# A change to a kernel

A Trainium2 kernel in Tile for eight cores. Each change is traced through the code before it is run; then its result is given, and at the end why.

## The inputs

From the reference program:

~~~python
kernel_name = 'mk_seq_preln_d1_jaxref_r8_d914cf'
_drawn_inputs = setup_float32
def setup_float32(seed: int=0):
    np.random.seed(seed)
    _w = jnp.asarray
    def _L0_attn_setup():
        import jax, jax.numpy as jnp
        import numpy as np
        N_HEADS = 16
        HEAD_DIM = 64
        DIM = 128
        BATCH = 2
        SEQ = 256
        key = jax.random.key(0)
        ks = jax.random.split(key, 6)
        hd = N_HEADS * HEAD_DIM
        scale_in = 1.0 / np.sqrt(DIM)
        scale_out = 1.0 / np.sqrt(hd)
        return {'x': jax.random.normal(ks[0], (BATCH, SEQ, DIM), dtype=jnp.float32), 'Wq': jax.random.normal(ks[1], (DIM, hd), dtype=jnp.float32) * scale_in, 'Wk': jax.random.normal(ks[2], (DIM, hd), dtype=jnp.float32) * scale_in, 'Wv': jax.random.normal(ks[3], (DIM, hd), dtype=jnp.float32) * scale_in, 'Wo': jax.random.normal(ks[4], (hd, DIM), dtype=jnp.float32) * scale_out, 'bo': jnp.zeros((DIM,), dtype=jnp.float32)}
    _L0_attn_in = _L0_attn_setup()
    def _L0_ffn_setup():
        import jax, jax.numpy as jnp
        import numpy as np
        NUM_EXPERTS = 160
        TOP_K = 8
        ROUTED_SCALE = 2.5
        HIDDEN = 128
        INTER = 64
        key = jax.random.key(0)
        ks = jax.random.split(key, 7)
        B, S = (1, 256)
        return {'hidden_states': jax.random.normal(ks[0], (B, S, HIDDEN), dtype=jnp.float32), 'router_w': jax.random.normal(ks[1], (NUM_EXPERTS, HIDDEN), dtype=jnp.float32) * 0.02, 'expert_bias': jnp.zeros((NUM_EXPERTS,), dtype=jnp.float32), 'w_gate': jax.random.normal(ks[2], (NUM_EXPERTS, INTER, HIDDEN), dtype=jnp.float32) * 0.02, 'w_down': jax.random.normal(ks[3], (NUM_EXPERTS, HIDDEN, INTER), dtype=jnp.float32) * 0.02, 'w_gate_shared': jax.random.normal(ks[4], (INTER, HIDDEN), dtype=jnp.float32) * 0.02, 'w_down_shared': jax.random.normal(ks[5], (HIDDEN, INTER), dtype=jnp.float32) * 0.02}
    _L0_ffn_in = _L0_ffn_setup()
    _d = {'L0_attn_x': _L0_attn_in['x'], 'L0_attn_Wq': _L0_attn_in['Wq'], 'L0_attn_Wk': _L0_attn_in['Wk'], 'L0_attn_Wv': _L0_attn_in['Wv'], 'L0_attn_Wo': _L0_attn_in['Wo'], 'L0_attn_bo': _L0_attn_in['bo'], 'L0_ffn_router_w': _L0_ffn_in['router_w'], 'L0_ffn_expert_bias': _L0_ffn_in['expert_bias'], 'L0_ffn_w_gate': _L0_ffn_in['w_gate'], 'L0_ffn_w_down': _L0_ffn_in['w_down'], 'L0_ffn_w_gate_shared': _L0_ffn_in['w_gate_shared'], 'L0_ffn_w_down_shared': _L0_ffn_in['w_down_shared']}
    _x0 = _d['L0_attn_x']
    _d['L0_attn_x'] = jax.random.normal(jax.random.fold_in(jax.random.key(0), 1), (16, 256, 128), dtype=_x0.dtype)
    del _x0
    return _d
def setup_float32(seed=0):
    import zlib
    import numpy as np
    out = dict(_drawn_inputs(seed))
    spreads = {'L0_attn_bo': (0.0, 0.1), 'L0_ffn_expert_bias': (0.0, 0.578)}
    factors = {'L0_ffn_router_w': 3.685,
     'L0_ffn_w_gate': 3.522,
     'L0_ffn_w_down': 3.508,
     'L0_ffn_w_gate_shared': 3.117,
     'L0_ffn_w_down_shared': 3.07}
    for name, (base, spread) in spreads.items():
        noise = np.random.default_rng([zlib.crc32(name.encode()), seed]).standard_normal(out[name].shape)
        drawn = base * np.exp(spread * noise) if base else spread * noise
        out[name] = jnp.asarray(drawn.astype(out[name].dtype))
    for name, factor in factors.items():
        out[name] = (out[name] * factor).astype(out[name].dtype)
    return out
def setup_inputs():
    return {k: jnp.asarray(v).astype(jnp.bfloat16) for k, v in setup_float32(0).items()}
~~~

## The kernel

This version passes the check below. Lines that stand in the diff are not repeated here, as marked.

~~~python
# ... lines 1 to 3 stand in the diff
BF = mybir.dt.bfloat16
F32 = mybir.dt.float32
# ... lines 6 to 11 stand in the diff
        "L0_attn_x": (MESH, None, None),
        "L0_ffn_w_gate": (MESH, None, None),
        "L0_ffn_w_down": (MESH, None, None),
    }
def kernel(tc, ins, outs):
    nc = tc.nc
    x_in = ins["L0_attn_x"]
    out = outs[0]
    NT, NB, H, D, E, NP = 4, 2, 16, 64, 160, 8
    groups = [list(range(8))]
    from contextlib import ExitStack
    ctx = ExitStack()
    with ctx:
# ... lines 25 to 51 stand in the diff
        rw_b = const.tile([32, 128], BF, name="rw_b")
        nc.sync.dma_start(out=rw_a[:], in_=ins["L0_ffn_router_w"][0:128, :])
        nc.sync.dma_start(out=rw_b[:], in_=ins["L0_ffn_router_w"][128:160, :])
        wo = const.tile([128, 8, 128], BF, name="wo")
        nc.sync.dma_start(out=wo[:], in_=ins["L0_attn_Wo"][:, :].rearrange("(k p) d -> p k d", p=128))
        wgs = const.tile([64, 128], BF, name="wgs")
        wds = const.tile([128, 64], BF, name="wds")
        nc.sync.dma_start(out=wgs[:], in_=ins["L0_ffn_w_gate_shared"][:, :])
        nc.sync.dma_start(out=wds[:], in_=ins["L0_ffn_w_down_shared"][:, :])
        eb_b = const.tile([128, E], BF, name="eb_b")
        nc.sync.dma_start(out=eb_b[:], in_=ins["L0_ffn_expert_bias"][:].partition_broadcast(128))
# ... lines 63 to 90 stand in the diff
                    scalar2=rs[:, i : i + 1],
# ... lines 92 to 300 stand in the diff
~~~

## The check

Each version is built for the chip and then run in the instruction-level simulator with its race detector on. The run must end, and the outputs must be finite and agree with the reference within bounds. A version can fail by a data race, a semaphore race, a deadlock, NaN or inf, wrong values, a read of memory that it has not written, or a refusal by the build. The simulator fills memory that was never written with NaN and refuses most reads of bytes that still belong to an earlier tile. Tile gives a tile its slot at its first write; tiles of one tag take their slots in the order in which the code first writes them, while other ready work may be reordered; a deadlock over slots is found when the kernel is built.

## Change 1, to the kernel above

~~~diff
--- before.py
+++ after.py
@@ -1,3 +1,4 @@
+import re
 import concourse.bass as bass
 from concourse import mybir
 from concourse.masks import make_identity
@@ -6,6 +7,23 @@
 ACTF = mybir.ActivationFunctionType
 ALU = mybir.AluOpType
 AX = mybir.AxisListType
+ORDER = """
+xT0 xTc0 xT1 q02 xTc1 k00 q02e k03 k10 k00e k03e q01 k10e k01 q01e q03 k01e q00 q03e k02 A1 k02e q00e v10 A3 E1 v10e v01 k13 wg1 v01e E3 q11
+A7 k13e wg0 wg1e q11e A4 v00 E7 wg0e wd1 wd0 v00e E4 k12 A2 wd0e B1 E2 wd1e A6 B4 N1 q12 E6 N4 A0 q13 q12e v31 E0 A5 k12e v11 q13e v31e B0
+v11e A14 N0 v20 E5 v30 v20e B3 B2 v30e N3 B6 A15 E14 N2 sw N6 T0 E15 swc A11 B7 T0e E11 B5 k11 N7 O0 k11e v21 A10 X0 v21e A13 N5 q10 E10 B11
+La0 T1 N11 E13 B14 A9 q10e B10 E9 Lb0 A12 T1e R0 E12 Rc0 A8 N14 L0 O1 Lg0 E8 N10 B9 G0 Ka0 Th0 B12 Pb0 N9 G1 U0 Kb0 B8 X1 B13 N12 C0 La1 S10
+N13 Ss0 gt0 G2 U1 C0e S20 B15 N8 U2 G3 N15 T2 U3 Lb1 gs0 G4 T2e R1 T3 U4 Rc1 G5 Sx0 T3e L1 S11 G6 U5 Lg1 O3 Ka1 U6 O2 M0 G7 X3 Ss1 X2 Th1 M1
+G8 Pb1 U7 S21 La2 D0 Sx1 D1 U8 M2 G9 La3 gt1 D2 U9 Kb1 gs1 G10 M3 C1 U10 G11 Lb3 C1e D3 U11 M4 G12 Lb2 R3 D4 M5 U12 G13 Rc3 M6 L3 R2 G14 U13
+Rc2 M7 L2 D5 U14 Lg2 D6 Lg3 M8 D7 Th2 Th3 Ka2 D8 Pb3 Pb2 M9 S13 gt2 G15 Ss3 gs2 G16 U15 M10 D9 Ka3 S12 U16 S23 D10 Sx3 G17 M11 Ss2 gt3 G18
+Kb3 U17 M12 S22 C3 gs3 U18 D11 C3e G19 M13 G20 U19 F0 D12 M14 D13 U20 Sx2 M15 G21 D14 Kb2 U21 M16 C2 M17 D15 C2e G22 D16 M18 U22 G23 M19 D17
+U23 G24 D18 U24 G25 D19 U25 G26 F1 M20 U26 G27 D20 M21 U27 G28 M22 D21 U28 G29 M23 D22 U29 M24 G30 D23 M25 U30 G31 M26 D24 U31 G32 M27 D25
+U32 G33 M28 D26 U33 G34 M29 D27 U34 G35 M30 D28 U35 D29 M31 G36 F2 M32 G37 U36 D30 D31 U37 M33 D32 M34 D33 M35 G38 G39 M36 U38 D34 D35 U39
+M37 D36 M38 D37 M39 D38 D39 F3
+"""
+ENG = dict(p.split(":") for p in """
+q00e:D k00e:A q01e:D k01e:A q02e:A k02e:A q03e:D k03e:D v00e:D v01e:D v10e:D v11e:A q10e:D k10e:A q11e:D k11e:D q12e:D k12e:D q13e:A k13e:D
+v20e:D v21e:A v30e:A v31e:D wg0e:D wd0e:D wg1e:A wd1e:D T0e:D C0e:D T1e:D C1e:D T2e:D C2e:D T3e:D C3e:D
+""".split())
 MESH = ("core_a", "core_b", "hbm")
 def input_shard_spec():
     return {
@@ -25,27 +43,25 @@
         const = ctx.enter_context(tc.tile_pool(name="const", bufs=1))
         work = ctx.enter_context(tc.tile_pool(name="work", bufs=2))
         pexp = ctx.enter_context(tc.tile_pool(name="pexp", bufs=5))
-        cbp = ctx.enter_context(tc.tile_pool(name="cbp", bufs=11))
-        moe = ctx.enter_context(tc.tile_pool(name="moe", bufs=4))
+        cbp = ctx.enter_context(tc.tile_pool(name="cbp", bufs=12))
+        moe = ctx.enter_context(tc.tile_pool(name="moe", bufs=3))
         dram = ctx.enter_context(tc.tile_pool(name="dram", bufs=1, space=bass.MemoryType.DRAM))
-        ps2 = ctx.enter_context(tc.tile_pool(name="ps2", bufs=3, space=bass.MemoryType.PSUM))
-        ps1 = ctx.enter_context(tc.tile_pool(name="ps1", bufs=2, space=bass.MemoryType.PSUM))
+        ps2 = ctx.enter_context(tc.tile_pool(name="ps2", bufs=2, space=bass.MemoryType.PSUM))
+        ps1 = ctx.enter_context(tc.tile_pool(name="ps1", bufs=4, space=bass.MemoryType.PSUM))
         x_sb = const.tile([128, NT, 128], BF, name="x_sb")
         nc.sync.dma_start(
             out=x_sb[:].rearrange("p (b t) d -> p b (t d)", b=2), in_=x_in[:, :, :].rearrange("b (p t) d -> p b (t d)", t=2)
         )
-        wg_n = const.tile([128, 10, 128], BF, name="wg_n")
-        nc.scalar.dma_start(
-            out=wg_n[:], in_=ins["L0_ffn_w_gate"][:, :, :].rearrange("(k a) i h -> (a i) k h", a=2)
-        )
-        wd_n = const.tile([128, 20, 64], BF, name="wd_n")
-        nc.sync.dma_start(out=wd_n[:], in_=ins["L0_ffn_w_down"][:, :, :].rearrange("e h i -> h e i"))
         wq = const.tile([128, 1024], BF, name="wq")
         wk = const.tile([128, 1024], BF, name="wk")
         wv = const.tile([128, 1024], BF, name="wv")
         nc.scalar.dma_start(out=wq[:], in_=ins["L0_attn_Wq"][:, :])
         nc.sync.dma_start(out=wk[:], in_=ins["L0_attn_Wk"][:, :])
         nc.scalar.dma_start(out=wv[:], in_=ins["L0_attn_Wv"][:, :])
+        wg_n = const.tile([128, 10, 128], BF, name="wg_n")
+        nc.sync.dma_start(out=wg_n[:], in_=ins["L0_ffn_w_gate"][:, :, :].rearrange("e i h -> (e i) h").rearrange("(p f) h -> p f h", f=10))
+        wd_n = const.tile([128, 20, 64], BF, name="wd_n")
+        nc.sync.dma_start(out=wd_n[:], in_=ins["L0_ffn_w_down"][:, :, :].rearrange("e h i -> h e i"))
         bo_b = const.tile([128, 128], BF, name="bo_b")
         nc.sync.dma_start(out=bo_b[:], in_=ins["L0_attn_bo"][:].partition_broadcast(128))
         rw_a = const.tile([128, 128], BF, name="rw_a")
@@ -63,28 +79,42 @@
         ident = const.tile([128, 128], BF, name="ident")
         make_identity(nc, ident[:])
         mhalf = const.tile([128, NT], F32, name="mhalf")
-        nc.vector.memset(mhalf[:], -0.5)
         warm = const.tile([128, 512], BF, name="warm")
-        nc.vector.memset(warm[:], 0.0)
-        va = const.tile([128, NT, H, 65], BF, name="va")
+        va = [[const.tile([128, 8, 65], BF, name=f"va{t}{h}") for h in range(2)] for t in range(NT)]
         wgsT = const.tile([128, 128], BF, name="wgsT")
         wdsT = const.tile([128, 128], BF, name="wdsT")
-        pwarm = ps2.tile([128, 2, 512], F32, name="pwarm", tag="two")
-        for i in range(10):
-            nc.tensor.matmul(pwarm[:, 0, :], lhsT=warm[:, 0:128], rhs=warm[:], start=True, stop=True)
-        def layernorm(src, dst, n):
-            st = work.tile([128, n, 6], F32, name="ln_st")
-            mv = work.tile([128, n, 2], F32, name="ln_mv")
+        xn = const.tile([128, NT, 128], BF, name="xn")
+        xnT = [const.tile([128, 256], BF, name=f"xnT{b}") for b in range(NB)]
+        wmine = [const.tile([128, 10, 128], BF, name=f"wmine{h}") for h in range(2)]
+        wallg = const.tile([128, 8, 1280], BF, name="wallg")
+        walld = const.tile([128, 8, 1280], BF, name="walld")
+        qT = [[const.tile([128, 2, 256], BF, name=f"qT{b}{h}") for h in range(4)] for b in range(NB)]
+        kT = [[const.tile([128, 2, 256], BF, name=f"kT{b}{h}") for h in range(4)] for b in range(NB)]
+        xb = [const.tile([128, 128], F32, name=f"xb{g}") for g in range(NT)]
+        rwT = const.tile([128, E], BF, name="rwT")
+        x1 = [const.tile([128, 128], F32, name=f"x1{g}") for g in range(NT)]
+        gs = [const.tile([128, 1], F32, name=f"gs{g}") for g in range(NT)]
+        x2T = [const.tile([128, 128], BF, name=f"x2T{g}") for g in range(NT)]
+        rcs = const.tile([128, NT, H], F32, name="rcs")
+        ob = [const.tile([128, 2, 128], BF, name=f"ob{b}") for b in range(NB)]
+        oall = [const.tile([128, 8, 256], BF, name=f"oall{b}") for b in range(NB)]
+        cbq = []
+        st = {}
+        def ln_stats(src, n):
+            stt = work.tile([128, n, 6], F32, name="ln_st", tag="ln_st")
+            mv = work.tile([128, n, 2], F32, name="ln_mv", tag="ln_mv")
             for i in range(n):
-                nc.vector.bn_stats(out=st[:, i, :], in_=src[:, i, :])
+                nc.vector.bn_stats(out=stt[:, i, :], in_=src[:, i, :])
             for i in range(n):
-                nc.vector.bn_aggr(out=mv[:, i, :], in_=st[:, i, :])
-            rs = work.tile([128, n], F32, name="ln_rs")
-            ve = work.tile([128, n], F32, name="ln_ve")
+                nc.vector.bn_aggr(out=mv[:, i, :], in_=stt[:, i, :])
+            ve = work.tile([128, n], F32, name="ln_ve", tag="ln_ve")
             nc.vector.tensor_scalar_add(ve[:], mv[:, :, 1], 1e-5)
+            rs = work.tile([128, n], F32, name="ln_rs", tag="ln_rs")
             nc.gpsimd.tensor_tensor(out=rs[:], in0=ve[:], in1=mhalf[:, 0:n], op=ALU.pow)
+            return mv, rs
+        def ln_apply(src, dst, n, mv, rs, eng=nc.vector):
             for i in range(n):
-                nc.vector.tensor_scalar(
+                eng.tensor_scalar(
                     out=dst[:, i, :],
                     in0=src[:, i, :],
                     scalar1=mv[:, i, 0:1],
@@ -92,209 +122,280 @@
                     op0=ALU.subtract,
                     op1=ALU.mult,
                 )
-        xn = const.tile([128, NT, 128], BF, name="xn")
-        layernorm(x_sb, xn, NT)
-        xnT = const.tile([128, 512], BF, name="xnT")
-        pt = ps1.tile([128, 512], BF, name="pt", tag="one")
-        for i in range(NT):
-            nc.tensor.transpose(pt[:, i * 128 : (i + 1) * 128], xn[:, i, :], ident[:])
-        nc.vector.tensor_copy(xnT[:], pt[:])
-        wmine = const.tile([128, 2, 10, 128], BF, name="wmine")
-        wflat = wmine[:].rearrange("p s k f -> p (s k) f")
-        for k0, k1 in ((0, 8), (8, 10), (10, 18), (18, 20)):
-            pw = ps1.tile([128, 8, 128], BF, name="pw", tag="one")
-            for k in range(k0, k1):
-                src = wg_n[:, k, :] if k < 10 else wd_n[:, 2 * (k - 10) : 2 * (k - 10) + 2, :].rearrange("p a i -> p (a i)")
-                nc.tensor.transpose(pw[:, k - k0, :], src, ident[:])
-            nc.scalar.copy(wflat[:, k0:k1, :], pw[:, 0 : k1 - k0, :])
-        wall = const.tile([128, 8, 2 * 10 * 128], BF, name="wall")
-        mine2 = wmine[:].rearrange("p s k f -> p (s k f)")
-        with tc.collective(replica_groups=groups, shared_outs=[wall[:]], sems=1) as cc:
-            (recv,) = cc.sems
-            inc = cc.remote_dma_broadcast_einops(wall[:], mine2, remote_sem=recv, repeat="R p f -> S p R f")
-            cc.wait_inc(recv, inc, acquire=[wall[:]])
-        def wgT(t):
-            r, k = divmod(t, 10)
-            return wall[:, r, k * 128 : (k + 1) * 128]
-        def wdT(t):
-            r, k = divmod(t, 10)
-            return wall[:, r, 1280 + k * 128 : 1280 + (k + 1) * 128]
-        qT = const.tile([128, NP, 512], BF, name="qT")
-        kT = const.tile([128, NP, 512], BF, name="kT")
-        for g in range(4):
-            for w, dst, eng in ((wq, qT, "a"), (wk, kT, "v")):
-                ps = ps2.tile([128, 2, 512], F32, name="qk", tag="two")
-                for j in range(2):
-                    p = 2 * g + j
-                    nc.tensor.matmul(ps[:, j, :], lhsT=w[:, p * 128 : (p + 1) * 128], rhs=xnT[:], start=True, stop=True)
-                if eng == "a":
-                    nc.scalar.copy(dst[:, 2 * g : 2 * g + 2, :], ps[:])
-                else:
-                    nc.vector.tensor_copy(dst[:, 2 * g : 2 * g + 2, :], ps[:])
-        nc.vector.memset(va[:, :, :, 64:65], 1.0)
-        for t in range(NT):
-            ps = ps2.tile([128, 2, 512], F32, name="vv", tag="two")
+        def evac(n, dst, src):
+            if ENG[n] == "A":
+                nc.scalar.copy(dst, src)
+            else:
+                nc.vector.tensor_copy(dst, src)
+        def xT(b):
+            pt = st["xT", b] = ps1.tile([128, 256], BF, name="pt", tag="one")
+            for i in range(2):
+                nc.tensor.transpose(pt[:, i * 128 : (i + 1) * 128], xn[:, 2 * b + i, :], ident[:])
+        def xTc(b):
+            nc.vector.tensor_copy(xnT[b][:], st.pop(("xT", b))[:])
+        def q(b, u, w=wq, key="q"):
+            ps = st[key, b, u] = ps1.tile([128, 2, 256], F32, name="qk", tag="one")
             for j in range(2):
-                nc.tensor.matmul(
-                    ps[:, j, :], lhsT=xnT[:, t * 128 : (t + 1) * 128], rhs=wv[:, j * 512 : (j + 1) * 512], start=True, stop=True
-                )
-            if t % 2 == 0:
-                nc.scalar.copy(va[:, t, :, 0:64], ps[:].rearrange("p a (h d) -> p (a h) d", d=64))
-            else:
-                nc.vector.tensor_copy(va[:, t, :, 0:64], ps[:].rearrange("p a (h d) -> p (a h) d", d=64))
-        xb = const.tile([128, NT, 128], F32, name="xb")
-        for i in range(NT):
-            nc.vector.tensor_tensor(out=xb[:, i, :], in0=x_sb[:, i, :], in1=bo_b[:], op=ALU.add)
-        rwT = const.tile([128, E], BF, name="rwT")
-        def small_weights():
+                p = 2 * u + j
+                nc.tensor.matmul(ps[:, j, :], lhsT=w[:, p * 128 : (p + 1) * 128], rhs=xnT[b][:], start=True, stop=True)
+        def k(b, u):
+            q(b, u, wk, "k")
+        def qe(b, u):
+            evac(f"q{b}{u}e", qT[b][u][:], st.pop(("q", b, u))[:])
+        def ke(b, u):
+            evac(f"k{b}{u}e", kT[b][u][:], st.pop(("k", b, u))[:])
+        def v(t, h):
+            ps = st["v", t, h] = ps1.tile([128, 512], F32, name="vv", tag="one")
+            tt = t % 2 * 128
+            nc.tensor.matmul(ps[:], lhsT=xnT[t // 2][:, tt : tt + 128], rhs=wv[:, h * 512 : (h + 1) * 512], start=True, stop=True)
+        def ve(t, h):
+            evac(f"v{t}{h}e", va[t][h][:, :, 0:64], st.pop(("v", t, h))[:].rearrange("p (h d) -> p h d", d=64))
+        def wg(h):
+            pw = st["wg", h] = ps1.tile([128, 5, 128], BF, name="pw", tag="one")
+            for i in range(5):
+                nc.tensor.transpose(pw[:, i, :], wg_n[:, 5 * h + i, :], ident[:])
+        def wd(h):
+            pw = st["wd", h] = ps1.tile([128, 5, 128], BF, name="pw", tag="one")
+            for i in range(5):
+                t = 5 * h + i
+                nc.tensor.transpose(pw[:, i, :], wd_n[:, 2 * t : 2 * t + 2, :].rearrange("p a i -> p (a i)"), ident[:])
+        def wge(h):
+            view = wmine[0][:].rearrange("p k f -> p (k f)").rearrange("p (q f) -> p f q", f=10)
+            evac(f"wg{h}e", view[:, 5 * h : 5 * h + 5, :], st.pop(("wg", h))[:])
+            gather("g")
+        def wde(h):
+            evac(f"wd{h}e", wmine[1][:, 5 * h : 5 * h + 5, :], st.pop(("wd", h))[:])
+            gather("d")
+        def gather(which):
+            st["n", which] = st.get(("n", which), 0) + 1
+            for i, (w, dst) in enumerate((("g", wallg), ("d", walld))):
+                if st.get(("n", w)) == 2 and (w == "g" or st.get(("n", "g")) == 3):
+                    st["n", w] = 3
+                    with tc.collective(replica_groups=groups, shared_outs=[dst[:]], sems=1) as cc:
+                        (recv,) = cc.sems
+                        inc = cc.remote_dma_broadcast_einops(
+                            dst[:], wmine[i][:].rearrange("p k f -> p (k f)"), remote_sem=recv, repeat="R p f -> S p R f"
+                        )
+                        cc.wait_inc(recv, inc, acquire=[dst[:]])
+        def sw():
             pr = ps1.tile([128, E], BF, name="pr", tag="one")
             nc.tensor.transpose(pr[:, 0:128], rw_a[:], ident[:])
             nc.tensor.transpose(pr[:, 128:160], rw_b[:], ident[0:32, 0:32])
-            nc.vector.tensor_copy(rwT[:], pr[:])
-            nc.vector.memset(wgsT[:], 0.0)
-            nc.vector.memset(wdsT[:], 0.0)
             pg = ps1.tile([128, 2, 128], BF, name="pg", tag="one")
             nc.tensor.transpose(pg[:, 0, 0:64], wgs[:], ident[0:64, 0:64])
             nc.tensor.transpose(pg[0:64, 1, :], wds[:], ident[:])
+            st["sw"] = pr, pg
+        def swc():
+            pr, pg = st.pop("sw")
+            nc.vector.tensor_copy(rwT[:], pr[:])
             nc.vector.tensor_copy(wgsT[:, 0:64], pg[:, 0, 0:64])
             nc.vector.tensor_copy(wdsT[0:64, :], pg[0:64, 1, :])
-        x1 = const.tile([128, NT, 128], F32, name="x1")
-        x2T = [const.tile([128, 256], BF, name=f"x2T{b}") for b in range(NB)]
-        cb = [[None] * 10 for b in range(NB)]
-        rcs = const.tile([128, NT, H], F32, name="rcs")
-        def attention(b):
-            cs = slice(b * 256, (b + 1) * 256)
-            at = work.tile([128, 2, 1024], BF, name="a_sb", tag="a_sb", bufs=1)
-            for g in range(4):
-                pT = []
+        def A(n):
+            g, u = divmod(n, 4)
+            b, it = divmod(g, 2)
+            ps = st["A", n] = ps2.tile([128, 2, 512], F32, name="s_ji", tag="two")
+            for pp in range(2):
                 for jt in range(2):
-                    ps = ps2.tile([128, 2, 512], F32, name="s_ji", tag="two")
-                    for pp in range(2):
-                        p = 2 * g + pp
-                        for o in range(2):
-                            r = slice(64 * o, 64 * o + 64)
-                            nc.tensor.matmul(
-                                ps[:, o, pp * 256 : (pp + 1) * 256],
-                                lhsT=kT[r, p, b * 256 + jt * 128 : b * 256 + jt * 128 + 128],
-                                rhs=qT[r, p, cs],
-                                start=True,
-                                stop=True,
-                            )
-                    e = pexp.tile([128, 2, 512], BF, name="pT", tag="pT")
-                    nc.scalar.activation(e[:], ps[:], ACTF.Exp, scale=0.125)
-                    pT.append(e)
-                for it in range(2):
-                    po = ps1.tile([128, 4, 65], F32, name="po", tag="one")
-                    for c in range(4):
-                        pp, o = divmod(c, 2)
-                        h = 4 * g + c
-                        for jt in range(2):
-                            nc.tensor.matmul(
-                                po[:, c, :],
-                                lhsT=pT[jt][:, o, pp * 256 + it * 128 : pp * 256 + it * 128 + 128],
-                                rhs=va[:, 2 * b + jt, h, :],
-                                start=(jt == 0),
-                                stop=(jt == 1),
-                            )
-                    rc = rcs[:, 2 * b + it, 4 * g : 4 * g + 4].unsqueeze(2)
-                    nc.vector.reciprocal(rc, po[:, :, 64:65])
-                    nc.vector.tensor_tensor(
-                        out=at[:, it, g * 256 : (g + 1) * 256].rearrange("p (c d) -> p c d", d=64),
-                        in0=po[:, :, 0:64],
-                        in1=rc.to_broadcast([128, 4, 64]),
-                        op=ALU.mult,
+                    for o in range(2):
+                        r = slice(64 * o, 64 * o + 64)
+                        c0 = (2 * pp + jt) * 128
+                        nc.tensor.matmul(
+                            ps[:, o, c0 : c0 + 128],
+                            lhsT=kT[b][u][r, pp, jt * 128 : jt * 128 + 128],
+                            rhs=qT[b][u][r, pp, it * 128 : it * 128 + 128],
+                            start=True,
+                            stop=True,
+                        )
+        def E_(n):
+            e = st["E", n] = pexp.tile([128, 2, 512], BF, name="pT", tag="pT")
+            nc.scalar.activation(e[:], st.pop(("A", n))[:], ACTF.Exp, scale=0.125)
+        def B(n):
+            g, u = divmod(n, 4)
+            b, it = divmod(g, 2)
+            e = st.pop(("E", n))
+            po = st["B", n] = ps1.tile([128, 4, 65], F32, name="po", tag="one")
+            for c in range(4):
+                pp, o = divmod(c, 2)
+                h = 4 * u + c
+                for jt in range(2):
+                    c0 = (2 * pp + jt) * 128
+                    nc.tensor.matmul(
+                        po[:, c, :],
+                        lhsT=e[:, o, c0 : c0 + 128],
+                        rhs=va[2 * b + jt][h // 8][:, h % 8, :],
+                        start=(jt == 0),
+                        stop=(jt == 1),
                     )
-            for it in range(2):
-                aT = work.tile([128, 8, 128], BF, name="aT", tag="aT")
-                pa = ps1.tile([128, 8, 128], BF, name="pa", tag="one")
-                for k in range(8):
-                    nc.tensor.transpose(pa[:, k, :], at[:, it, k * 128 : (k + 1) * 128], ident[:])
-                nc.vector.tensor_copy(aT[:], pa[:])
-                pw_ = ps1.tile([128, 128], F32, name="pwo", tag="one")
-                for k in range(8):
-                    nc.tensor.matmul(pw_[:], lhsT=aT[:, k, :], rhs=wo[:, k, :], start=(k == 0), stop=(k == 7))
-                nc.vector.tensor_tensor(out=x1[:, 2 * b + it, :], in0=pw_[:], in1=xb[:, 2 * b + it, :], op=ALU.add)
-        def router(b):
-            x2 = work.tile([128, 2, 128], BF, name="x2", tag="x2", bufs=2)
-            layernorm(x1[:, 2 * b : 2 * b + 2, :], x2, 2)
-            pt2 = ps1.tile([128, 256], BF, name="pt2", tag="one")
-            for it in range(2):
-                nc.tensor.transpose(pt2[:, it * 128 : (it + 1) * 128], x2[:, it, :], ident[:])
-            nc.vector.tensor_copy(x2T[b][:], pt2[:])
-            pl = ps1.tile([128, 2, E], F32, name="pl", tag="one")
-            for it in range(2):
-                nc.tensor.matmul(pl[:, it, :], lhsT=x2T[b][:, it * 128 : (it + 1) * 128], rhs=rwT[:], start=True, stop=True)
-            lg = work.tile([128, 2, E], F32, name="lg", tag="lg")
-            nc.vector.tensor_tensor(out=lg[:], in0=pl[:], in1=eb_b[:].unsqueeze(1).to_broadcast([128, 2, E]), op=ALU.add)
-            pb = work.tile([128, 2, E], F32, name="pb", tag="pb")
-            nc.scalar.activation(pb[:], lg[:], ACTF.Tanh, scale=0.5)
-            nc.vector.tensor_scalar(out=pb[:], in0=pb[:], scalar1=0.5, scalar2=0.5, op0=ALU.mult, op1=ALU.add)
-            t8 = work.tile([128, 2, 8], F32, name="t8", tag="t8")
-            rep = work.tile([128, 2, E], F32, name="rep", tag="rep")
-            for it in range(2):
-                nc.vector.max(out=t8[:, it, :], in_=pb[:, it, :])
-                nc.vector.match_replace(out=rep[:, it, :], in_to_replace=t8[:, it, :], in_values=pb[:, it, :], imm_value=-1.0)
-            ssum = work.tile([128, 2], F32, name="ssum", tag="ssum")
-            nc.vector.tensor_reduce(out=ssum[:], in_=t8[:], op=ALU.add, axis=AX.X)
-            nc.vector.tensor_scalar(out=ssum[:], in0=ssum[:], scalar1=1e-9, scalar2=0.4, op0=ALU.add, op1=ALU.mult)
-            nc.vector.reciprocal(ssum[:], ssum[:])
-            nc.vector.scalar_tensor_tensor(out=rep[:], in0=rep[:], scalar=0.0, in1=pb[:], op0=ALU.is_lt, op1=ALU.mult)
-            cw = work.tile([128, 2, E], BF, name="cw", tag="cw")
-            nc.vector.tensor_tensor(out=cw[:], in0=rep[:], in1=ssum[:].unsqueeze(2).to_broadcast([128, 2, E]), op=ALU.mult)
-            pc = ps1.tile([80, 2, 256], BF, name="pc", tag="one")
-            for it in range(2):
-                for a in range(2):
-                    nc.tensor.transpose(
-                        pc[:, a, it * 128 : (it + 1) * 128], cw[:, it, :].rearrange("p (k a) -> p a k", a=2)[:, a, :], ident[:]
-                    )
-            cT = work.tile([80, 2, 256], BF, name="cT", tag="cT", bufs=2)
-            nc.vector.tensor_copy(cT[:], pc[:])
-            cd = dram.tile([2, 80, 256], BF, name=f"cd{b}")
-            nc.sync.dma_start(out=cd[:, :, :].rearrange("a k t -> k a t"), in_=cT[:])
-            for q in range(10):
-                cbt = cbp.tile([128, 8, 256], BF, name="cbt", tag="cbt")
-                src = cd[:, q * 8 : (q + 1) * 8, :].rearrange("a k t -> a (k t)").unsqueeze(1).to_broadcast([2, 64, 2048])
+        def N(n):
+            g, u = divmod(n, 4)
+            if ("at", g) not in st:
+                st["at", g] = work.tile([128, 1024], BF, name="a_sb", tag="a_sb", bufs=4)
+            po = st.pop(("B", n))
+            rc = rcs[:, g, 4 * u : 4 * u + 4].unsqueeze(2)
+            nc.vector.reciprocal(rc, po[:, :, 64:65])
+            nc.vector.tensor_tensor(
+                out=st["at", g][:, u * 256 : (u + 1) * 256].rearrange("p (c d) -> p c d", d=64),
+                in0=po[:, :, 0:64],
+                in1=rc.to_broadcast([128, 4, 64]),
+                op=ALU.mult,
+            )
+        def T(g):
+            pa = st["T", g] = ps1.tile([128, 8, 128], BF, name="pa", tag="one")
+            at = st.pop(("at", g))
+            for i in range(8):
+                nc.tensor.transpose(pa[:, i, :], at[:, i * 128 : (i + 1) * 128], ident[:])
+        def Te(g):
+            st["aT", g] = work.tile([128, 8, 128], BF, name="aT", tag="aT")
+            evac(f"T{g}e", st["aT", g][:], st.pop(("T", g))[:])
+        def O(g):
+            aT = st.pop(("aT", g))
+            pw_ = st["O", g] = ps1.tile([128, 128], F32, name="pwo", tag="one")
+            for i in range(8):
+                nc.tensor.matmul(pw_[:], lhsT=aT[:, i, :], rhs=wo[:, i, :], start=(i == 0), stop=(i == 7))
+        def X(g):
+            nc.vector.tensor_tensor(out=x1[g][:], in0=st.pop(("O", g))[:], in1=xb[g][:], op=ALU.add)
+        def La(g):
+            st["ln", g] = ln_stats(x1[g][:].unsqueeze(1), 1)
+        def Lb(g):
+            x2 = st["x2", g] = work.tile([128, 1, 128], BF, name="x2", tag="x2")
+            ln_apply(x1[g][:].unsqueeze(1), x2, 1, *st.pop(("ln", g)))
+        def R(g):
+            pt = st["R", g] = ps1.tile([128, 128], BF, name="pt2", tag="one")
+            nc.tensor.transpose(pt[:], st.pop(("x2", g))[:, 0, :], ident[:])
+        def Rc(g):
+            nc.vector.tensor_copy(x2T[g][:], st.pop(("R", g))[:])
+        def L(g):
+            pl = st["L", g] = ps1.tile([128, E], F32, name="pl", tag="one")
+            nc.tensor.matmul(pl[:], lhsT=x2T[g][:], rhs=rwT[:], start=True, stop=True)
+        def Lg(g):
+            lg = st["lg", g] = work.tile([128, E], F32, name="lg", tag="lg")
+            nc.vector.tensor_tensor(out=lg[:], in0=st.pop(("L", g))[:], in1=eb_b[:], op=ALU.add)
+        def Th(g):
+            th = st["th", g] = work.tile([128, E], F32, name="th", tag="th")
+            nc.scalar.activation(th[:], st["lg", g][:], ACTF.Tanh, scale=0.5)
+        def Pb(g):
+            pb = st["pb", g] = work.tile([128, E], F32, name="pb", tag="pb")
+            nc.scalar.activation(pb[:], st.pop(("th", g))[:], ACTF.Copy, scale=0.5, bias=0.5)
+        def Ka(g):
+            lg = st["lg", g]
+            t8 = st["t8", g] = work.tile([128, 8], F32, name="t8", tag="t8")
+            nc.vector.max(out=t8[:], in_=lg[:])
+            rep = st["rep", g] = work.tile([128, E], F32, name="rep", tag="rep")
+            nc.vector.match_replace(out=rep[:], in_to_replace=t8[:], in_values=lg[:], imm_value=-3.0e38)
+        def Kb(g):
+            cw = st["cw", g] = work.tile([128, E], BF, name="cw", tag="cw")
+            nc.vector.scalar_tensor_tensor(
+                out=cw[:], in0=st.pop(("rep", g))[:], scalar=-2.9e38, in1=st.pop(("pb", g))[:], op0=ALU.is_lt, op1=ALU.mult
+            )
+        def gt(g):
+            t = st["gt", g] = work.tile([128, 8], F32, name="gtt", tag="gtt")
+            nc.scalar.activation(t[:], st["t8", g][:], ACTF.Tanh, scale=0.5)
+        def gs_(g):
+            t = st.pop(("gt", g))
+            nc.vector.tensor_scalar(out=t[:], in0=t[:], scalar1=0.5, scalar2=0.5, op0=ALU.mult, op1=ALU.add)
+            nc.vector.tensor_reduce(out=gs[g][:], in_=t[:], op=ALU.add, axis=AX.X)
+            nc.vector.tensor_scalar(out=gs[g][:], in0=gs[g][:], scalar1=1e-9, scalar2=0.4, op0=ALU.add, op1=ALU.mult)
+            nc.vector.reciprocal(gs[g][:], gs[g][:])
+        def C(g):
+            cw = st.pop(("cw", g))[:].rearrange("p (q k a) -> p k q a", k=8, a=2)
+            pc = st["C", g] = ps1.tile([20, 8, 128], BF, name="pc", tag="one")
+            for i in range(8):
+                nc.tensor.transpose(pc[:, i, :], cw[:, i], ident[:])
+        def Ce(g):
+            crow = work.tile([20, 8, 128], BF, name="crow", tag="crow")
+            evac(f"C{g}e", crow[:], st.pop(("C", g))[:])
+            pos["pend"] += [(crow, qq) for qq in range(10)]
+            spread()
+        def spread():
+            while pos["pend"] and len(cbq) - pos["m"] < 12:
+                crow, qq = pos["pend"].pop(0)
+                cbt = cbp.tile([128, 8, 128], BF, name="cbt", tag="cbt")
+                src = crow[2 * qq : 2 * qq + 2, :, :].rearrange("a k t -> a (k t)").unsqueeze(1).to_broadcast([2, 64, 1024])
                 nc.sync.dma_start(out=cbt[:].rearrange("p k t -> p (k t)"), in_=src)
-                cb[b][q] = cbt
-        ob = const.tile([128, NT, 128], BF, name="ob")
-        oall = const.tile([128, NB, 8, 256], BF, name="oall")
-        def moe_layer(b):
-            acc = ps1.tile([128, 2, 128], F32, name="acc", tag="one")
-            chunks = [[80]] + [list(range(c, c + 4)) for c in range(0, 80, 4)]
-            for ci, ch in enumerate(chunks):
-                n = len(ch)
-                z = ps2.tile([128, 4, 256], F32, name="z", tag="two")
-                for j, t in enumerate(ch):
-                    nc.tensor.matmul(z[:, j, :], lhsT=(wgT(t) if t < 80 else wgsT[:]), rhs=x2T[b][:], start=True, stop=True)
-                s = moe.tile([128, 4, 256], BF, name="s", tag="s")
-                nc.scalar.activation(s[:, 0:n, :], z[:, 0:n, :], ACTF.Silu)
-                if ch[0] < 80:
-                    hw = moe.tile([128, 4, 256], BF, name="hw", tag="hw")
-                    nc.vector.tensor_tensor(out=hw[:], in0=s[:], in1=cb[b][ch[0] // 8][:, ch[0] % 8 : ch[0] % 8 + 4, :], op=ALU.mult)
-                else:
-                    hw = s
-                for j, t in enumerate(ch):
-                    for it in range(2):
-                        nc.tensor.matmul(
-                            acc[:, it, :],
-                            lhsT=hw[:, j, it * 128 : (it + 1) * 128],
-                            rhs=(wdT(t) if t < 80 else wdsT[:]),
-                            start=(t == 80 and it == 0),
-                            stop=(t == 79 and it == 1),
-                        )
-            nc.vector.tensor_tensor(out=ob[:, 2 * b : 2 * b + 2, :], in0=acc[:], in1=x1[:, 2 * b : 2 * b + 2, :], op=ALU.add)
-            with tc.collective(replica_groups=groups, shared_outs=[oall[:, b]], sems=1) as cc:
+                cbq.append(cbt)
+        def S1(g):
+            z = st["S1", g] = ps1.tile([128, 128], F32, name="zs", tag="one")
+            nc.tensor.matmul(z[:], lhsT=wgsT[:], rhs=x2T[g][:], start=True, stop=True)
+        def Ss(g):
+            s = st["ss", g] = moe.tile([128, 128], BF, name="ss", tag="ss", bufs=2)
+            nc.scalar.activation(s[:], st.pop(("S1", g))[:], ACTF.Silu)
+        def S2(g):
+            ph = st["S2", g] = ps1.tile([128, 128], F32, name="ph", tag="one")
+            nc.tensor.matmul(ph[:], lhsT=st.pop(("ss", g))[:], rhs=wdsT[:], start=True, stop=True)
+        def Sx(g):
+            nc.vector.tensor_tensor(out=x1[g][:], in0=st.pop(("S2", g))[:], in1=x1[g][:], op=ALU.add)
+        def G(i):
+            g, c = divmod(i, 10)
+            z = st["z", i] = ps2.tile([128, 8, 128], F32, name="z", tag="two")
+            for j in range(8):
+                r, kk = divmod(8 * c + j, 10)
+                nc.tensor.matmul(z[:, j, :], lhsT=wallg[:, r, kk * 128 : (kk + 1) * 128], rhs=x2T[g][:], start=True, stop=True)
+        def U(i):
+            s = st["s", i] = moe.tile([128, 8, 128], BF, name="s", tag="s", bufs=12)
+            nc.scalar.activation(s[:], st.pop(("z", i))[:], ACTF.Silu)
+        def M(i):
+            hw = st["hw", i] = moe.tile([128, 8, 128], BF, name="hw", tag="hw")
+            nc.vector.tensor_tensor(out=hw[:], in0=st.pop(("s", i))[:], in1=cbq[i][:], op=ALU.mult)
+            pos["m"] = i + 1
+            spread()
+        def D_(i):
+            g, c = divmod(i, 10)
+            if c == 0:
+                st["acc", g] = ps1.tile([128, 128], F32, name="acc", tag="one")
+            hw = st.pop(("hw", i))
+            for j in range(8):
+                r, kk = divmod(8 * c + j, 10)
+                nc.tensor.matmul(
+                    st["acc", g][:],
+                    lhsT=hw[:, j, :],
+                    rhs=walld[:, r, kk * 128 : (kk + 1) * 128],
+                    start=(c == 0 and j == 0),
+                    stop=(c == 9 and j == 7),
+                )
+        def F(g):
+            b, it = divmod(g, 2)
+            nc.vector.scalar_tensor_tensor(
+                out=ob[b][:, it, :], in0=st.pop(("acc", g))[:], scalar=gs[g][:], in1=x1[g][:], op0=ALU.mult, op1=ALU.add
+            )
+            if it == 0:
+                return
+            with tc.collective(replica_groups=groups, shared_outs=[oall[b][:]], sems=1) as cc:
                 (recv,) = cc.sems
                 inc = cc.remote_dma_broadcast_einops(
-                    oall[:, b], ob[:, 2 * b : 2 * b + 2, :].rearrange("p a f -> p (a f)"), remote_sem=recv, repeat="R p f -> S p R f"
+                    oall[b][:], ob[b][:].rearrange("p a f -> p (a f)"), remote_sem=recv, repeat="R p f -> S p R f"
                 )
-                cc.wait_inc(recv, inc, acquire=[oall[:, b]])
+                cc.wait_inc(recv, inc, acquire=[oall[b][:]])
             dst = out[:, :, :].rearrange("(r b) (p t) d -> b p r (t d)", b=2, t=2)[b]
-            nc.sync.dma_start(out=dst, in_=oall[:, b])
-        attention(0)
-        small_weights()
-        router(0)
-        attention(1)
-        router(1)
-        moe_layer(0)
-        moe_layer(1)
+            nc.sync.dma_start(out=dst, in_=oall[b][:])
+        pos = {"m": 0, "pend": []}
+        stage = {
+            "xT": xT, "xTc": xTc, "q": q, "k": k, "v": v, "qe": qe, "ke": ke, "ve": ve, "wg": wg, "wd": wd, "wge": wge, "wde": wde,
+            "sw": sw, "swc": swc, "A": A, "E": E_, "B": B, "N": N, "T": T, "Te": Te, "O": O, "X": X, "La": La, "Lb": Lb, "R": R,
+            "Rc": Rc, "L": L, "Lg": Lg, "Th": Th, "Pb": Pb, "Ka": Ka, "Kb": Kb, "gt": gt, "gs": gs_, "C": C, "Ce": Ce, "S1": S1,
+            "Ss": Ss, "S2": S2, "Sx": Sx, "G": G, "U": U, "M": M, "D": D_, "F": F,
+        }
+        def run(name):
+            m = re.fullmatch(r"(S[12]|[A-Za-z]+)(\d*)(e?)", name)
+            fn, num, tail = m.groups()
+            args = [int(c) for c in num] if fn in ("q", "k", "v") else [int(num)] if num else []
+            stage[fn + tail](*args)
+        EN = mybir.EngineType
+        with tc.manual_schedule(engines={EN.PE, EN.Activation, EN.DVE}):
+            V, S = nc.vector.tensor_copy, nc.scalar.copy
+            nc.vector.memset(mhalf[:], -0.5)
+            nc.vector.memset(warm[:], 0.0)
+            for t in range(NT):
+                for h in range(2):
+                    nc.vector.memset(va[t][h][:, :, 64:65], 1.0)
+            nc.vector.memset(wgsT[:], 0.0)
+            nc.vector.memset(wdsT[:], 0.0)
+            pwarm = ps2.tile([128, 2, 512], F32, name="pwarm", tag="two")
+            for i in range(9):
+                nc.tensor.matmul(pwarm[:, 0, :], lhsT=warm[:, 0:128], rhs=warm[:], start=True, stop=True)
+            ln = [ln_stats(x_sb[:, 2 * b : 2 * b + 2, :], 2) for b in range(2)]
+            for b in range(2):
+                ln_apply(x_sb[:, 2 * b : 2 * b + 2, :], xn[:, 2 * b : 2 * b + 2, :], 2, *ln[b])
+            for i in range(NT):
+                nc.gpsimd.tensor_tensor(out=xb[i][:], in0=x_sb[:, i, :], in1=bo_b[:], op=ALU.add)
+            for name in ORDER.split():
+                run(name)
~~~

### Trace

1. The diff, in order.
 - Imports and constants: `re`, an `ORDER` string of stage names, and an `ENG` map that picks ACT or DVE for each evacuation.
 - Pools: cbp 11→12, moe 4→3, ps2 3→2, ps1 2→4. The weight loads move, and `wg_n` is now viewed p-major with f=10.
 - Const tiles are split: `va[t][h]`, `qT[b][u]`, `kT[b][u]`, `x1[g]`, `x2T[g]`, `wallg`, `walld`, `gs[g]`.
 - Layernorm is cut into stats and apply.
 - The main body becomes stage functions that pass tiles through `st`.
 - The DRAM bounce of the gates becomes `crow` plus a broadcast DMA into `cbt`, queued in `pos["pend"]` and `cbq`.
 - Shared-expert stages S1, Ss, S2, Sx are added, and MoE stages G, U, M, D, F run per token tile.
 - `manual_schedule` fixes PE, ACT and DVE, then runs `ORDER`.

2. PSUM space. "two" holds 4 KiB, or 2 banks, times 2 = 4 banks. "one" holds at most 2 KiB (`qk` 2·256·4, `pa` 8·128·2, `vv` 512·4), times 4 = 4 banks. The sum is 8 of 8. Each matmul output stays in one bank: `z[:, j, :]` is 512 bytes, so four share a bank exactly.

3. Does tag "one" ever need a fifth slot? Counting first writes against last reads along `ORDER`:
 - The opening `xT1 q02 xTc1 k00 q02e k03 k10` peaks at 3.
 - `sw` takes two tiles (`pr`, `pg`) when only `po` of B6 is live, giving 3; `swc` later drops two.
 - `C0 La1 S10` reaches 4 (B8, B13, C0, S10); N13 follows.
 - At `S12 U16 S23 D10` the live ones are acc0, S12, S23, acc1 = 4; Sx3 and Ss2 then release two.
 - `S22 C3` gives 4 again, and `C3e`, then F0, release.
 There is never a fifth, so no cycle forms here.

4. Tag "two": an A waits for its E and a G for its U. `A1 A3 E1 E3 A7 A4`, `A10 A13 E10`, `G15 G16 U15` and `G38 G39 U38` all stay at 2. Tag `pT` (5) peaks at {3,7,2,6,0} and {15,13,9,12,8}. Tag `hw` (3) peaks at M5, M6, M7 before D5 and at 17, 18, 19 before D17. Tag `s` (12) never has U that far ahead of M. The two-slot work tags hold too: `Lg2` and `Lg3` come after both readers of lg0 and lg1, `Lb3` after R0, and `T3e` after O1.

5. Names. `run` matches `S[12]` first, so "S10" is S1 with 0 and "Ss0" falls to letters. "q02e" becomes `qe(0, 2)` and "xTc0" becomes `xTc`. All resolve in `stage`.

6. Producers before readers. B1 needs `va[0][0]` and `va[1][0]`: v00e and v10e stand earlier. B6 reads the h=1 halves, and v01e, v11e stand earlier. The column 64 ones come from the memset, and `wgsT`/`wdsT` are zeroed whole before `swc`. A12 follows k10e and q10e. Sx0 overwrites `x1[0]` after Lb0 read it; Sx3 and Sx2 come after Lb3 and Lb2.

7. Weight layout. `wg_n[p, f]` is row p·10+f. The view "p (q f) -> p f q" puts transposed block f at column q·10+f, which is again the row number, so each 128 columns hold two experts. `walld` tiles hold (a i) on partitions in the same order. The gates use "(q k a)": expert 16q+2k+a, so `crow` partition 2qq+a with index k feeds tile 8qq+k, and the 64-fold broadcast fills partitions a·64+i. These agree.

8. Broadcast source: dim 0 steps rows of `crow` and the later dims are steps 0 and 1 within a row. The Trainium skill's SBUF page takes partitions from dim 0 alone, which this source keeps. The DMA runs from `nc.sync` without a cast.

9. Which token tile does each `cbt` hold? M(i) reads `in1=cbq[i][:]`, purely by position. G(i) takes `g, c = divmod(i, 10)` and uses `x2T[g]`; `D_` and `F` use the same g. So `cbq[20..29]` must hold the gates of tile 2 and `cbq[30..39]` those of tile 3.
 `cbq` is filled from `pos["pend"].pop(0)`, and `pend` grows by `pos["pend"] += [(crow, qq) for qq in range(10)]` in `Ce(g)`. No g is recorded; the order of Ce calls is the only key.

10. Running Ce through `ORDER`. C0e: `len(cbq)`=0, m=0, so ten tiles go in as 0..9. C1e stands after M3 (m=4), and 10..15 go in at once with the rest following the M's up to 19. Next, "S22 C3 gs3 U18 D11 C3e" comes before "C2 M17 D15 C2e". At C3e M12 has run, so m=13 and `len(cbq)`=20; the loop pushes entries while len−13<12, so indices 20..24 are taken from tile 3's `crow`. M13 through M17 push 25..29, still tile 3. C2e then supplies 30..39.

11. Does something later reorder them? `spread` only appends, and M's `cbq[i]` has no mapping. M20 therefore multiplies silu of tile 2's hidden values by tile 3's selected gates, and F2 scales by `gs[2]`; M30..39 get tile 2's gates with tile 3's tokens. Slots and semaphores stay consistent, so nothing stops the run. All bytes are written and finite.

12. Is the difference large? Tiles 2 and 3 are batch b=1, half of each core's tokens. With 8 of 160 experts chosen per token, the swapped gates pick almost entirely different experts, scaled by 2.5/sum. With w_gate and w_down near 0.07 per element, the routed term is roughly 0.1 to 0.2 beside an x1 of order 1, and it is replaced by an unrelated sum. The bound itself is not printed, but this is far above bf16 rounding.

13. Weighing. Slot counts, PSUM banks and first reads close in steps 2 to 6. The swapped C3e/C2e order against the positional `cbq[i]` is certain on every schedule. The forecast is a run that ends with finite but wrong outputs in the second batch of each core.

Verdict before the run: it gives wrong values (chance of passing: 4 in 100).

### Result

The version was refused by the build.

~~~text
AssertionError: matmul: the stationary operand (lhsT) lowers to [[160, 128], [16, 10], [1, 2]], which must be a [K, M] pattern with exactly one free dimension (got 3 dims including the partition dim); slice or rearrange lhsT so its free dims merge (the compiler back end: "RHS AP can only have one free dimension")
~~~

## Trying a fix

The build refuses the stationary operand of the transpose in `C(g)`. The view `"p (q k a) -> p k q a"` of the 160-column `cw` leaves `cw[:, i]` with 10 values of q at step 16 and 2 of a at step 1: the message's `[16, 10]` and `[1, 2]` beside the partition dimension `[160, 128]`. They cannot merge, because eight values of k lie between neighbouring q. The new line `nc.tensor.transpose(pc[:, i, :], cw[:, i], ident[:])` sets it off. A repair can make each k's 20 gates one run, in the order 2q+a that `crow` needs. Separate transposes per a into the 20 partitions of `pc` would start an output at partition 10, so here `Kb` should write `cw` k-major. Other printed stationary operands have one free dimension. Steps 9 to 11 name a hidden fault, tile 3's gates queued before tile 2's; its `ORDER` line is mended too.

~~~diff
--- before.py
+++ after.py
@@ -16,5 +16,5 @@
 G8 Pb1 U7 S21 La2 D0 Sx1 D1 U8 M2 G9 La3 gt1 D2 U9 Kb1 gs1 G10 M3 C1 U10 G11 Lb3 C1e D3 U11 M4 G12 Lb2 R3 D4 M5 U12 G13 Rc3 M6 L3 R2 G14 U13
 Rc2 M7 L2 D5 U14 Lg2 D6 Lg3 M8 D7 Th2 Th3 Ka2 D8 Pb3 Pb2 M9 S13 gt2 G15 Ss3 gs2 G16 U15 M10 D9 Ka3 S12 U16 S23 D10 Sx3 G17 M11 Ss2 gt3 G18
-Kb3 U17 M12 S22 C3 gs3 U18 D11 C3e G19 M13 G20 U19 F0 D12 M14 D13 U20 Sx2 M15 G21 D14 Kb2 U21 M16 C2 M17 D15 C2e G22 D16 M18 U22 G23 M19 D17
+Kb2 U17 M12 S22 C2 gs3 U18 D11 C2e G19 M13 G20 U19 F0 D12 M14 D13 U20 Sx2 M15 G21 D14 Kb3 U21 M16 C3 M17 D15 C3e G22 D16 M18 U22 G23 M19 D17
 U23 G24 D18 U24 G25 D19 U25 G26 F1 M20 U26 G27 D20 M21 U27 G28 M22 D21 U28 G29 M23 D22 U29 M24 G30 D23 M25 U30 G31 M26 D24 U31 G32 M27 D25
 U32 G33 M28 D26 U33 G34 M29 D27 U34 G35 M30 D28 U35 D29 M31 G36 F2 M32 G37 U36 D30 D31 U37 M33 D32 M34 D33 M35 G38 G39 M36 U38 D34 D35 U39
@@ -285,7 +285,11 @@
         def Kb(g):
             cw = st["cw", g] = work.tile([128, E], BF, name="cw", tag="cw")
-            nc.vector.scalar_tensor_tensor(
-                out=cw[:], in0=st.pop(("rep", g))[:], scalar=-2.9e38, in1=st.pop(("pb", g))[:], op0=ALU.is_lt, op1=ALU.mult
-            )
+            cwv = cw[:].rearrange("p (k q a) -> p a q k", k=8, a=2)
+            repv = st.pop(("rep", g))[:].rearrange("p (q k a) -> p a q k", k=8, a=2)
+            pbv = st.pop(("pb", g))[:].rearrange("p (q k a) -> p a q k", k=8, a=2)
+            for a in range(2):
+                nc.vector.scalar_tensor_tensor(
+                    out=cwv[:, a, :, :], in0=repv[:, a, :, :], scalar=-2.9e38, in1=pbv[:, a, :, :], op0=ALU.is_lt, op1=ALU.mult
+                )
         def gt(g):
             t = st["gt", g] = work.tile([128, 8], F32, name="gtt", tag="gtt")
@@ -298,8 +302,8 @@
             nc.vector.reciprocal(gs[g][:], gs[g][:])
         def C(g):
-            cw = st.pop(("cw", g))[:].rearrange("p (q k a) -> p k q a", k=8, a=2)
+            cw = st.pop(("cw", g))[:].rearrange("p (k m) -> p k m", k=8)
             pc = st["C", g] = ps1.tile([20, 8, 128], BF, name="pc", tag="one")
             for i in range(8):
-                nc.tensor.transpose(pc[:, i, :], cw[:, i], ident[:])
+                nc.tensor.transpose(pc[:, i, :], cw[:, i, :], ident[:])
         def Ce(g):
             crow = work.tile([20, 8, 128], BF, name="crow", tag="crow")
~~~

Each transpose now reads 20 adjacent columns, and row 2q+a is unchanged. The two writes per `cw` cover all 160 columns with two free dimensions each. Ka2 and Pb2 stand before the moved Kb2, so `cbq[20..29]` gets tile 2 and `cbq[30..39]` tile 3; the PSUM and slot counts stay as they were. The remaining risk is a fault the refusal hid: the broadcast DMA from the SBUF tile `crow`, a collective under the manual schedule, or a slot deadlock. Chance of passing: 77 in 100.

The patched version passed the check.

The run confirms that the build accepts the 20-column operands and that the outputs pass; the patched version was not run on a chip. For the check, the patch cures the refusal and gives up only the single-instruction form of `Kb`. The `ORDER` swap was not tested alone, so the pass does not prove it necessary. It makes `cbq` match by order; recording g with each entry of `pend` and having `M` look the gates up by token tile would be another way, which was not run.

## Why change 1 failed

The rule is the message's: a stationary operand must be a [K, M] pattern with exactly one free dimension, and a transpose's data is that operand. Two free dimensions with counts above 1 merge only where the outer step equals the inner count times the inner step. Before the change the gates went through `rearrange("p (k a) -> p a k", a=2)[:, a, :]`, which fixes a and leaves k alone, at step 2: strided, yet one free dimension.

On a chip. The build refuses this version, so no program exists and nothing reaches a chip.

The trace in hindsight. Step 7 is true as far as it goes but stops short: it checked that expert 16q+2k+a lands in the right row, and did not check what `cw[:, i]` becomes as a PE operand. The other regrouped transpose source, `wd_n[:, 2 * t : 2 * t + 2, :].rearrange("p a i -> p (a i)")`, merges into one run; this one does not.

Steps 9 and 10 hold against the code: `C3e` stands before `C2e`, while `cbq[i]` is positional. The patched version exchanges the two tiles in `ORDER`, so its run shows neither the wrong values nor the size that step 12 estimates. What is false is step 11's "nothing stops the run" and the forecast of a finished run in step 13 and the verdict: the build refuses the transpose before any value exists.

To carry over. When a change feeds a rearranged slice to a PE transpose or as lhsT, write out its [step, count] pairs and check that the free dimensions merge into one, besides checking which elements it selects.
